# A change to a kernel

A Trainium2 kernel in Tile for eight cores. Each change is traced through the code before it is run; then its result is given, and at the end why.

## The inputs

From the reference program:

~~~python
kernel_name = 'mk_vit_tower_postln_d1_tok_img256_r4_0890c2'
~~~

The reference program's inputs, by name, type and shape, before any split over the cores:

~~~text
x: bfloat16 [128, 64, 64, 64]
L0_tok_ln_q_w: bfloat16 [64]
L0_tok_ln_q_b: bfloat16 [64]
L0_tok_Wq: bfloat16 [64, 64]
L0_tok_ln_kv_w: bfloat16 [64]
L0_tok_ln_kv_b: bfloat16 [64]
L0_tok_Wkv: bfloat16 [128, 64]
L0_tok_proj_w: bfloat16 [64, 64]
L0_tok_proj_b: bfloat16 [64]
L0_attn_w_qkv: bfloat16 [64, 192]
L0_attn_w_proj: bfloat16 [64, 64]
L0_attn_b_proj: bfloat16 [64]
L0_attn_slopes: bfloat16 [8]
L0_ffn_router_w: bfloat16 [8, 64]
L0_ffn_w1: bfloat16 [8, 64, 64]
L0_ffn_b1: bfloat16 [8, 64]
L0_ffn_w2: bfloat16 [8, 64, 64]
L0_ffn_b2: bfloat16 [8, 64]
~~~

## The kernel

This version passes the check below. Lines that stand in the diff are not repeated here, as marked.

~~~python
import concourse.bass as bass
import concourse.tile as tile
from concourse import mybir
F32 = mybir.dt.float32
BF = mybir.dt.bfloat16
AF = mybir.ActivationFunctionType
OP = mybir.AluOpType
AX = mybir.AxisListType
NPAIR = 8
EPS = 1e-5
def input_shard_spec():
    return {"x": (("core_a", "core_b", "hbm"), None, None, None)}
def kernel(tc, ins, outs):
    nc = tc.nc
    V, S, G, T, SY = nc.vector, nc.scalar, nc.gpsimd, nc.tensor, nc.sync
    x = ins["x"]
    out = outs[0]
# ... lines 18 to 35 stand in the diff
        G.memset(idf[:], 0.0)
        G.affine_select(out=idf[:], in_=idf[:], compare_op=OP.not_equal, fill=1.0, base=0,
                        pattern=[[-1, 128]], channel_multiplier=1)
        idb = C([128, 128], BF, "idb")
        V.tensor_copy(idb[:], idf[:])
        onesbd = C([128, 128], BF, "onesbd")
        G.memset(onesbd[:], 0.0)
        G.memset(onesbd[0:64, 0:64], 1.0 / 64)
        G.memset(onesbd[64:128, 64:128], 1.0 / 64)
        cbd = C([128, 128], F32, "cbd")
        V.tensor_sub(cbd[:], idf[:], onesbd[:])
        cbd_b = C([128, 128], BF, "cbd_b")
        V.tensor_copy(cbd_b[:], cbd[:])
        cbd2_b = C([128, 128], BF, "cbd2_b")
        V.tensor_scalar_mul(cbd2_b[:], cbd[:], 2.0)
        poolw = C([128, 128], BF, "poolw")
        V.tensor_scalar_mul(poolw[:], idf[:], 1.0 / 16)
        cdup = C([64, 128], F32, "cdup")
        V.tensor_copy(cdup[:, 0:64], cbd[0:64, 0:64])
        V.tensor_copy(cdup[:, 64:128], cbd[0:64, 0:64])
        hm16 = C([128, 16], F32, "hm16")
        G.memset(hm16[:], 1.0)
        G.affine_select(out=hm16[:], in_=hm16[:], compare_op=OP.is_ge, fill=0.0, base=0,
                        pattern=[[-8, 16]], channel_multiplier=1)
        G.affine_select(out=hm16[:], in_=hm16[:], compare_op=OP.is_ge, fill=0.0, base=7,
                        pattern=[[8, 16]], channel_multiplier=-1)
        hm8 = C([128, 8], F32, "hm8")
        V.tensor_add(hm8[:], hm16[:, 0:8], hm16[:, 8:16])
        hsw = C([128, 2, 32], BF, "hsw")
        G.memset(hsw[:], 0.0)
        stw = C([128, 2, 32], BF, "stw")
        G.memset(stw[:], 0.0)
        for hf in range(2):
# ... lines 69 to 84 stand in the diff
            t = C(shape, BF, name)
            (eng or S).dma_start(out=t[:], in_=ap)
            return t
        names = ["L0_tok_ln_q_w", "L0_tok_ln_q_b", "L0_tok_ln_kv_w", "L0_tok_ln_kv_b", "L0_tok_proj_b", "L0_attn_b_proj"]
        vecs = C([128, 6], BF, "vecs")
        b1raw = C([128, 4], BF, "b1raw")
        with nc.allow_non_contiguous_dma(reason="tiny vectors"):
            for i, nm in enumerate(names):
                for d in range(2):
                    S.dma_start(out=vecs[64 * d:64 * d + 64, i:i + 1], in_=ins[nm].rearrange("(p o) -> p o", o=1))
            S.dma_start(out=b1raw[:], in_=ins["L0_ffn_b1"].rearrange("(a b) f -> (b f) a", b=2))
        vf = C([128, 6], F32, "vf")
        V.tensor_copy(vf[:], vecs[:])
        b1 = C([128, 4], F32, "b1")
        V.tensor_copy(b1[:], b1raw[:])
        lnqw, lnqb, lnkw, lnkb, projb, bproj = [vf[:, i:i + 1] for i in range(6)]
        wkv = load(ins["L0_tok_Wkv"][:, :], [128, 64], "wkv")
        wq = load(ins["L0_tok_Wq"][:, :], [64, 64], "wq")
        prj = load(ins["L0_tok_proj_w"][:, :], [64, 64], "prj")
        wqkv = load(ins["L0_attn_w_qkv"][:, :], [64, 192], "wqkv")
        wpj = load(ins["L0_attn_w_proj"][:, :], [64, 64], "wpj")
        rw = load(ins["L0_ffn_router_w"][:, :], [8, 64], "rw")
        w1r = C([128, 8, 64], BF, "w1r")
        for d in range(2):
            S.dma_start(out=w1r[64 * d:64 * d + 64, :, :], in_=ins["L0_ffn_w1"].rearrange("e c f -> c e f"))
        w2r = C([128, 4, 64], BF, "w2r")
        S.dma_start(out=w2r[:], in_=ins["L0_ffn_w2"].rearrange("(a b) f c -> (b f) a c", b=2))
        b2r = load(ins["L0_ffn_b2"][:, :], [8, 64], "b2r")
        slop = C([128, 8], BF, "slop")
        S.dma_start(out=slop[:], in_=ins["L0_attn_slopes"].rearrange("(o h) -> o h", o=1).to_broadcast([128, 8]))
        nsl = C([128, 8], F32, "nsl")
        V.tensor_scalar_mul(nsl[:], slop[:], -1.0)
        def transpose_sb(src, rows, cols, name, dup=1):
            p = psA.tile([128, 128], BF, name="a", tag="a")
            T.transpose(p[0:cols, 0:rows], src, idb[0:rows, 0:rows])
            t = C([cols, dup * rows], F32, name)
            for d in range(dup):
                V.tensor_copy(t[:, d * rows:(d + 1) * rows], p[0:cols, 0:rows])
            return t
        def blockdiag(dst, ps, c0):
            G.memset(dst, 0.0)
            V.tensor_copy(dst[0:64, 0:64], ps[0:64, c0:c0 + 64])
            V.tensor_copy(dst[64:128, 64:128], ps[64:128, c0:c0 + 64])
        wkvT = transpose_sb(wkv[:], 128, 64, "wkvT")
        wkvTs = C([64, 128], F32, "wkvTs")
        V.tensor_scalar_mul(wkvTs[:], wkvT[:], lnkw[0:64])
        p = pa()
        T.matmul(p[:, 0:128], lhsT=cdup[:], rhs=wkvTs[:], start=True, stop=True)
# ... lines 133 to 139 stand in the diff
        p = pa()
        T.matmul(p[:, 0:64], lhsT=cdup[:], rhs=wqTs[:], start=True, stop=True)
        wq_bd = C([128, 128], BF, "wq_bd")
        blockdiag(wq_bd[:], p, 0)
        p = pa()
        T.matmul(p[:, 0:1], lhsT=wqT[:], rhs=lnqb[0:64], start=True, stop=True)
# ... lines 146 to 158 stand in the diff
        V.tensor_copy(wvTd[:, 64:128], wkvT[:, 64:128])
        T.matmul(p[:, 0:1], lhsT=wvTd[:], rhs=lnkb[0:64], start=True, stop=True)
        bv = C([128, 1], F32, "bv")
        V.tensor_copy(bv[:], p[:, 0:1])
        p = pa()
        T.matmul(p[:, 0:1], lhsT=prjT[:], rhs=bv[0:64], start=True, stop=True)
        cprj = C([128, 1], F32, "cprj")
        V.tensor_add(cprj[:], p[:, 0:1], projb)
        wf = C([64, 192], F32, "wf")
        V.tensor_copy(wf[:], wqkv[:])
        lq_bd = C([128, 128], BF, "lq_bd")
        lk_bd = C([128, 128], BF, "lk_bd")
        lkv_bd = C([128, 256], BF, "lkv_bd")
        p = pa()
        T.matmul(p[:, 0:192], lhsT=idup[:], rhs=wf[:], start=True, stop=True)
        blockdiag(lq_bd[:], p, 0)
# ... lines 175 to 188 stand in the diff
        p = pa()
# ... lines 190 to 223 stand in the diff
            V.tensor_copy(w1p[64 * d:64 * d + 64, d, :, :], w1r[64 * d:64 * d + 64].rearrange("p (a b) f -> p a (b f)", b=2))
        w2c = C([128, 4, 64], BF, "w2c")
        for a in range(4):
            p = psA.tile([128, 128], BF, name="a", tag="a")
            T.transpose(p[0:64, :], w2r[:, a, :], idb[:])
            w2T = C([64, 128], F32, "w2T%d" % a)
            V.tensor_copy(w2T[:], p[0:64, :])
            p2 = pa()
            T.matmul(p2[:, 0:64], lhsT=w2T[:], rhs=cdup[:, 0:64], start=True, stop=True)
            V.tensor_copy(w2c[:, a, :], p2[:, 0:64])
        rwT = transpose_sb(rw[:], 8, 64, "rwT")
        p = pa()
        T.matmul(p[:, 0:8], lhsT=idup[:], rhs=rwT[:], start=True, stop=True)
        rw_bd = C([128, 16], BF, "rw_bd")
        G.memset(rw_bd[:], 0.0)
        V.tensor_copy(rw_bd[0:64, 0:8], p[0:64, 0:8])
        V.tensor_copy(rw_bd[64:128, 8:16], p[64:128, 0:8])
        b2T = transpose_sb(b2r[:], 8, 64, "b2T")
        b2Td = C([64, 2, 16], F32, "b2Td")
        V.memset(b2Td[:], 0.0)
        V.tensor_copy(b2Td[:, 0, 0:8], b2T[:])
        V.tensor_copy(b2Td[:, 1, 8:16], b2T[:])
        b2c = C([16, 2, 64], BF, "b2c")
        for d in range(2):
# ... lines 248 to 483 stand in the diff
~~~

## The check

Each version is built for the chip and then run in the instruction-level simulator with its race detector on. The run must end, and the outputs must be finite and agree with the reference within bounds. A version can fail by a data race, a semaphore race, a deadlock, NaN or inf, wrong values, a read of memory that it has not written, or a refusal by the build. The simulator fills memory that was never written with NaN and refuses most reads of bytes that still belong to an earlier tile. Tile gives a tile its slot at its first write; tiles of one tag take their slots in the order in which the code first writes them, while other ready work may be reordered; a deadlock over slots is found when the kernel is built.

## Change 1, to the kernel above

~~~diff
--- before.py
+++ after.py
@@ -18,18 +18,18 @@
     from contextlib import ExitStack
     with ExitStack() as es:
         cst = es.enter_context(tc.tile_pool(name="cst", bufs=1))
-        xp = es.enter_context(tc.tile_pool(name="xp", bufs=3))
+        xp = es.enter_context(tc.tile_pool(name="xp", bufs=4))
         wk = es.enter_context(tc.tile_pool(name="wk", bufs=2))
         ch = es.enter_context(tc.tile_pool(name="ch", bufs=4))
-        psA = es.enter_context(tc.tile_pool(name="psA", bufs=4, space=bass.MemoryType.PSUM))
+        dr = es.enter_context(tc.tile_pool(name="dr", bufs=2, space=bass.MemoryType.DRAM))
+        psA = es.enter_context(tc.tile_pool(name="psA", bufs=3, space=bass.MemoryType.PSUM))
         psB = es.enter_context(tc.tile_pool(name="psB", bufs=2, space=bass.MemoryType.PSUM))
-        psC = es.enter_context(tc.tile_pool(name="psC", bufs=2, space=bass.MemoryType.PSUM))
+        psH = es.enter_context(tc.tile_pool(name="psH", bufs=1, space=bass.MemoryType.PSUM))
+        psY = es.enter_context(tc.tile_pool(name="psY", bufs=1, space=bass.MemoryType.PSUM))
         def pa(name="a", dt=F32, n=512):
             return psA.tile([128, n], dt, name=name, tag="a")
         def pb(name="b"):
             return psB.tile([128, 512], F32, name=name, tag="b")
-        def pc(name="c"):
-            return psC.tile([128, 512], F32, name=name, tag="c")
         def C(shape, dt, name):
             return cst.tile(shape, dt, name=name)
         idf = C([128, 128], F32, "idf")
@@ -69,16 +69,6 @@
             V.tensor_copy(hsw[:, hf, 16 * hf:16 * hf + 16], hm16[:])
             G.memset(stw[0:64, hf, 16 * hf:16 * hf + 8], 1.0 / 64)
             G.memset(stw[64:128, hf, 16 * hf + 8:16 * hf + 16], 1.0 / 64)
-        bcw = C([128, 2, 128], BF, "bcw")
-        for hf in range(2):
-            tmp = C([128, 4, 32], BF, "bct%d" % hf)
-            V.memset(tmp[:], 0.0)
-            V.tensor_copy(tmp[:, :, 16 * hf:16 * hf + 16], hm16[:].unsqueeze(1).to_broadcast([128, 4, 16]))
-            p = psA.tile([128, 128], BF, name="a", tag="a")
-            T.transpose(p[:], tmp[:].rearrange("p a b -> p (a b)"), idb[:])
-            V.tensor_copy(bcw[:, hf, :], p[:])
-        hmfull = C([128, 8, 256], BF, "hmfull")
-        V.tensor_copy(hmfull[:], hm8[:].unsqueeze(2).to_broadcast([128, 8, 256]))
         hbd = C([128, 128], F32, "hbd")
         V.tensor_copy(hbd[:].rearrange("p (a d) -> p a d", d=8), hm16[:].unsqueeze(2).to_broadcast([128, 16, 8]))
         def load(ap, shape, name, eng=None):
@@ -133,7 +123,10 @@
         wk_bd = C([128, 128], BF, "wk_bd")
         blockdiag(wk_bd[:], p, 0)
         wv_bd = C([128, 128], BF, "wv_bd")
-        blockdiag(wv_bd[:], p, 64)
+        G.memset(wv_bd[:], 0.0)
+        wvv = wv_bd[:].rearrange("p (d i h) -> p i h d", i=2, h=8)
+        for d in range(2):
+            V.tensor_copy(wvv[64 * d:64 * d + 64, d, :, :], p[64 * d:64 * d + 64, 64:128].rearrange("p (h d) -> p h d", d=8))
         wqT = transpose_sb(wq[:], 64, 64, "wqT", dup=2)
         wqTs = C([64, 64], F32, "wqTs")
         V.tensor_scalar(wqTs[:], wqT[:, 0:64], lnqw[0:64], 0.125, op0=OP.mult, op1=OP.mult)
@@ -146,13 +139,20 @@
         bq = C([128, 1], F32, "bq")
         V.tensor_scalar_mul(bq[:], p[:, 0:1], 0.125)
         prjT = transpose_sb(prj[:], 64, 64, "prjT", dup=2)
+        perm = C([64, 128], F32, "perm")
+        V.tensor_copy(perm[:].rearrange("p (d i h) -> p i h d", i=2, h=8),
+                      idf[0:64, 0:64].rearrange("p (h d) -> p h d", d=8).unsqueeze(1).to_broadcast([64, 2, 8, 8]))
+        imk = C([128, 2], F32, "imk")
+        for d in range(2):
+            V.tensor_reduce(out=imk[:, d:d + 1], in_=hm16[:].rearrange("p (a i) -> p i a", i=2)[:, d, :], axis=AX.X, op=OP.add)
         prj_bd = C([128, 128], BF, "prj_bd")
         p = pa()
         idup = C([64, 128], F32, "idup")
         V.tensor_copy(idup[:, 0:64], idf[0:64, 0:64])
         V.tensor_copy(idup[:, 64:128], idf[0:64, 0:64])
-        T.matmul(p[:, 0:64], lhsT=idup[:], rhs=prjT[:, 0:64], start=True, stop=True)
-        blockdiag(prj_bd[:], p, 0)
+        T.matmul(p[:, 0:64], lhsT=perm[:], rhs=prjT[:, 0:64], start=True, stop=True)
+        for d in range(2):
+            V.tensor_scalar_mul(prj_bd[:, 64 * d:64 * d + 64], p[:, 0:64], imk[:, d:d + 1])
         p = pa()
         wvTd = C([64, 128], F32, "wvTd")
         V.tensor_copy(wvTd[:, 0:64], wkvT[:, 64:128])
@@ -175,14 +175,22 @@
         blockdiag(lk_bd[:], p, 64)
         V.tensor_copy(lkv_bd[:, 0:128], lk_bd[:])
         blockdiag(lkv_bd[:, 128:256], p, 128)
+        lqh = C([128, 8, 128], BF, "lqh")
+        hcol = C([128, 8, 128], BF, "hcol")
+        G.memset(hcol[:], 1.0)
+        for pat, bs, in (([[-1, 8], [0, 2], [1, 8], [0, 8]], 0),):
+            G.affine_select(out=hcol[:], in_=hcol[:], compare_op=OP.is_equal, fill=0.0, base=bs, pattern=pat, channel_multiplier=0)
+        V.tensor_mul(lqh[:], lq_bd[:].unsqueeze(1).to_broadcast([128, 8, 128]), hcol[:])
         wvT = transpose_sb(wqkv[:, 128:192], 64, 64, "lwvT", dup=2)
         wpjT = transpose_sb(wpj[:], 64, 64, "wpjT", dup=2)
         p = pa()
         T.matmul(p[:, 0:64], lhsT=wpjT[:], rhs=cdup[:, 0:64], start=True, stop=True)
         wpc = C([128, 64], F32, "wpc")
         V.tensor_copy(wpc[:], p[:, 0:64])
-        wpc_b = C([128, 64], BF, "wpc_b")
-        V.tensor_copy(wpc_b[:], wpc[:])
+        wpc_bd = C([128, 128], BF, "wpc_bd")
+        G.memset(wpc_bd[:], 0.0)
+        for d in range(2):
+            V.tensor_copy(wpc_bd[64 * d:64 * d + 64, 64 * d:64 * d + 64], wpc[64 * d:64 * d + 64, :])
         wpm = C([64, 8, 64], F32, "wpm")
         for h in range(8):
             V.tensor_scalar_mul(wpm[:, h, :], wpc[0:64, :], hm8[0:64, h:h + 1])
@@ -190,34 +198,40 @@
         T.matmul(p[:], lhsT=wvT[:], rhs=wpm[:].rearrange("p a b -> p (a b)"), start=True, stop=True)
         mp = C([128, 512], BF, "mp")
         V.tensor_copy(mp[:], p[:])
-        p = pa()
-        T.matmul(p[:, 0:1], lhsT=cdup[:], rhs=bproj[0:64], start=True, stop=True)
         SC = 8.0 ** -0.5
-        dif = C([128, 128], F32, "dif")
-        G.iota(dif[:], pattern=[[1, 128]], base=0, channel_multiplier=-1, allow_small_or_imprecise_dtypes=True)
-        V.tensor_scalar_max(dif[:], dif[:], 0.0)
-        lm = C([128, 8, 128], F32, "lm")
+        jm = C([128, 1], F32, "jm")
+        G.iota(jm[0:64], pattern=[[0, 1]], base=0, channel_multiplier=1, allow_small_or_imprecise_dtypes=True)
+        G.iota(jm[64:128], pattern=[[0, 1]], base=0, channel_multiplier=1, allow_small_or_imprecise_dtypes=True)
+        irow = C([128, 64], F32, "irow")
+        G.iota(irow[:], pattern=[[1, 64]], base=0, channel_multiplier=0, allow_small_or_imprecise_dtypes=True)
+        dif = C([128, 64], F32, "dif")
+        V.tensor_scalar(dif[:], irow[:], jm[:], 0.0, op0=OP.subtract, op1=OP.max)
+        lm = C([128, 8, 64], F32, "lm")
         for h in range(8):
             S.activation(lm[:, h, :], dif[:], AF.Exp, scale=nsl[:, h:h + 1])
         V.tensor_scalar_mul(lm[:], lm[:], SC)
-        G.affine_select(out=lm[:], in_=lm[:], compare_op=OP.is_ge, fill=0.0, base=0,
-                        pattern=[[0, 8], [1, 128]], channel_multiplier=-1)
+        for d in range(2):
+            G.affine_select(out=lm[64 * d:64 * d + 64], in_=lm[64 * d:64 * d + 64], compare_op=OP.is_ge, fill=0.0, base=0,
+                            pattern=[[0, 8], [1, 64]], channel_multiplier=-1)
         nslp = C([128, 1], F32, "nslp")
         ntmp = C([128, 8], F32, "ntmp")
         V.tensor_mul(ntmp[:], nsl[:], hm8[:])
         V.tensor_reduce(out=nslp[:], in_=ntmp[:], axis=AX.X, op=OP.add)
-        irow = C([128, 128], F32, "irow")
-        G.iota(irow[:], pattern=[[1, 128]], base=0, channel_multiplier=0, allow_small_or_imprecise_dtypes=True)
-        qdt = C([128, 128], F32, "qdt")
+        qdt = C([128, 64], F32, "qdt")
         S.activation(qdt[:], irow[:], AF.Exp, scale=nslp[:])
         V.tensor_scalar_mul(qdt[:], qdt[:], SC)
-        icol = C([128, 1], F32, "icol")
-        G.iota(icol[:], pattern=[[0, 1]], base=128, channel_multiplier=-1, allow_small_or_imprecise_dtypes=True)
-        kdt = C([128, 8], F32, "kdt")
-        S.activation(kdt[:], nsl[:], AF.Exp, scale=icol[:])
-        kdf = C([128, 2, 8, 8], F32, "kdf")
-        for d in range(2):
-            V.tensor_copy(kdf[:, d, :, :], kdt[:].unsqueeze(2).to_broadcast([128, 8, 8]))
+        icol = C([128, 4], F32, "icol")
+        for k, b0 in enumerate((64, 128, 192, 64)):
+            G.iota(icol[:, k:k + 1], pattern=[[0, 1]], base=b0, channel_multiplier=-1, allow_small_or_imprecise_dtypes=True)
+        V.tensor_scalar_max(icol[:], icol[:], 0.0)
+        kdt = C([128, 4, 8], F32, "kdt")
+        for k in range(4):
+            S.activation(kdt[:, k, :], nsl[:], AF.Exp, scale=icol[:, k:k + 1])
+        G.memset(kdt[64:128, 0, :], 0.0)
+        G.memset(kdt[64:128, 3, :], 0.0)
+        kdf = C([128, 4, 16, 8], F32, "kdf")
+        for d in range(2):
+            V.tensor_copy(kdf[:, :, 8 * d:8 * d + 8, :], kdt[:].unsqueeze(3).to_broadcast([128, 4, 8, 8]))
         w1p = C([128, 2, 4, 128], BF, "w1p")
         G.memset(w1p[:], 0.0)
         for d in range(2):
@@ -248,236 +262,323 @@
             p = pa()
             T.matmul(p[0:16, 0:64], lhsT=b2Td[:, d, :], rhs=cdup[:, 0:64], start=True, stop=True)
             V.tensor_copy(b2c[:, d, :], p[0:16, 0:64])
-        ebw = C([16, 2, 4, 2, 64], BF, "ebw")
-        G.memset(ebw[:], 1.0)
-        G.affine_select(out=ebw[:], in_=ebw[:], compare_op=OP.is_equal, fill=0.0, base=0,
-                        pattern=[[-8, 2], [-2, 4], [-1, 2], [0, 64]], channel_multiplier=1)
-        mine = C([128, 16, 128], BF, "mine")
         epsc = C([128, 1], F32, "epsc")
         V.memset(epsc[:], EPS)
+        LNEXP = "natural_log_exp_and_others"
+        xts, sqs, abcs, hps, h2s, cbs = {}, {}, {}, {}, {}, {}
         def rsqrt(out_, in_, tmp, scale=1.0):
             S.activation(tmp, in_, AF.Ln, bias=epsc[:], scale=scale)
             S.activation(out_, tmp, AF.Exp, scale=-0.5)
-        for pr in range(NPAIR):
-            xt = xp.tile([128, 4096], BF, name="xt", tag="xt")
+        def XV(t):
+            return t[:].rearrange("p (ph i pw j) -> p i j ph pw", ph=16, i=4, pw=16, j=4)
+        def gL(pr):
+            xt = xp.tile([128, 4096], BF, name="xt", tag="xt", bufs=3)
             SY.dma_start(out=xt[:], in_=x[2 * pr:2 * pr + 2].rearrange("b c h w -> (b c) (h w)"))
-            xv = xt[:].rearrange("p (ph i pw j) -> p i j ph pw", ph=16, i=4, pw=16, j=4)
-            sq = wk.tile([128, 4096], BF, name="sq", tag="sq")
-            S.activation(sq[:], xt[:], AF.Square)
-            sv = sq[:].rearrange("p (ph i pw j) -> p i j ph pw", ph=16, i=4, pw=16, j=4)
-            pool_ps = pc("pool")
+            sq = xp.tile([128, 4096], BF, name="sq", tag="sq", bufs=2)
+            xts[pr], sqs[pr] = xt, sq
+            for k in range(4):
+                sl = slice(1024 * k, 1024 * k + 1024)
+                G.tensor_mul(sq[:, sl], xt[:, sl], xt[:, sl])
+                yield
+        def chunkmm(dst, lhsT, src, j, first=True, last=True):
+            for i in range(4):
+                T.matmul(dst[:, i * 128:(i + 1) * 128], lhsT=lhsT, rhs=src[:, i, :, 2 * j:2 * j + 2, :],
+                         start=(first and i == 0), stop=(last and i == 3), skip_group_check=True)
+        def gA(pr):
+            xv, sv = XV(xts[pr]), XV(sqs[pr])
+            pl = pa("pl")
             for n in range(16):
-                T.matmul(pool_ps[:, 0:256], lhsT=poolw[:], rhs=xv[:, n // 4, n % 4, :, :], start=(n == 0), stop=(n == 15))
+                T.matmul(pl[:, 0:256], lhsT=poolw[:], rhs=xv[:, n // 4, n % 4, :, :], start=(n == 0), stop=(n == 15), skip_group_check=True)
             pool_f = wk.tile([128, 256], F32, name="pool_f")
-            V.tensor_scalar_add(pool_f[:], pool_ps[:, 0:256], cprj[:])
+            S.activation(pool_f[:], pl[:, 0:256], AF.Identity, bias=cprj[:])
             pool_b = wk.tile([128, 256], BF, name="pool_b")
-            S.copy(pool_b[:], pool_ps[:, 0:256])
-            qst = pc("qst")
+            S.copy(pool_b[:], pl[:, 0:256])
+            hps[pr] = pool_f
+            yield
+            qst = pa("qst")
             T.matmul(qst[:, 0:256], lhsT=cbd_b[:], rhs=pool_b[:], start=True, stop=True)
             qsq = wk.tile([128, 256], BF, name="qsq")
             S.activation(qsq[:], qst[:, 0:256], AF.Square)
-            qvp = pc("qvp")
+            qvp = pa("qvp")
             T.matmul(qvp[:, 0:256], lhsT=onesbd[:], rhs=qsq[:], start=True, stop=True)
             T.matmul(qvp[:, 256:512], lhsT=wq_bd[:], rhs=pool_b[:], start=True, stop=True)
-            qrs = wk.tile([128, 256], F32, name="qrs")
+            qrs = wk.tile([128, 256], F32, name="qrs", bufs=1)
             rsqrt(qrs[:], qvp[:, 0:256], qrs[:])
-            qn = wk.tile([128, 256], F32, name="qn")
+            qn = wk.tile([128, 256], F32, name="qn", bufs=1)
             V.tensor_mul(qn[:], qvp[:, 256:512], qrs[:])
             qb = wk.tile([128, 256], BF, name="qb")
             V.tensor_scalar_add(qb[:], qn[:], bq[:])
+            yield
             mean_ps = pb("mean")
             ex2_ps = pb("ex2")
-            for (dst, src) in ((mean_ps, xv), (ex2_ps, sv)):
-                for j in range(8):
+            for (dst, src, w) in ((mean_ps, xv, stw), (ex2_ps, sv, stw)):
+                for hf in range(2):
                     for i in range(4):
-                        T.matmul(dst[32 * (j % 4):32 * (j % 4) + 32, i * 128:(i + 1) * 128],
-                                 lhsT=stw[:, j // 4, :], rhs=src[:, i, :, 2 * j:2 * j + 2, :],
-                                 start=(j // 4 == 0 and i == 0), stop=(j // 4 == 1 and i == 3), skip_group_check=True)
-            msq = wk.tile([128, 512], F32, name="msq")
+                        for g in range(4):
+                            j = 4 * hf + g
+                            T.matmul(dst[32 * g:32 * g + 32, i * 128:(i + 1) * 128],
+                                     lhsT=w[:, hf, :], rhs=src[:, i, :, 2 * j:2 * j + 2, :],
+                                     start=(hf == 0 and i == 0), stop=(hf == 1 and i == 3), skip_group_check=True)
+                yield
+            msq = wk.tile([128, 512], F32, name="msq", bufs=1)
             S.activation(msq[:], mean_ps[:], AF.Square)
             var = wk.tile([128, 512], F32, name="var")
             V.tensor_sub(var[:], ex2_ps[:], msq[:])
             rst = wk.tile([128, 512], F32, name="rst")
             rsqrt(rst[:], var[:], var[:])
+            yield
             s_ps = pb("s")
-            vs = []
             for j in range(8):
                 kp = pa("kp")
-                for i in range(4):
-                    T.matmul(kp[:, i * 128:(i + 1) * 128], lhsT=wk_bd[:], rhs=xv[:, i, :, 2 * j:2 * j + 2, :],
-                             start=(i == 0), stop=(i == 3), skip_group_check=True)
+                chunkmm(kp, wk_bd[:], xv, j)
                 pkq = ch.tile([128, 16, 32], BF, name="pkq")
                 V.tensor_mul(pkq[:], kp[:].rearrange("p (n q) -> p n q", n=16),
                              qb[:, 32 * j:32 * j + 32].unsqueeze(1).to_broadcast([128, 16, 32]))
                 T.matmul(s_ps[32 * (j % 4):32 * (j % 4) + 32, :], lhsT=hsw[:, j // 4, :],
                          rhs=pkq[:].rearrange("p n q -> p (n q)"), start=(j // 4 == 0), stop=(j // 4 == 1), skip_group_check=True)
-                vp = pa("vp")
-                for i in range(4):
-                    T.matmul(vp[:, i * 128:(i + 1) * 128], lhsT=wv_bd[:], rhs=xv[:, i, :, 2 * j:2 * j + 2, :],
-                             start=(i == 0), stop=(i == 3), skip_group_check=True)
-                vb = ch.tile([128, 512], BF, name="vb", tag="vb", bufs=10)
-                S.copy(vb[:], vp[:])
-                vs.append(vb)
-            ss = wk.tile([128, 512], BF, name="ss")
-            V.tensor_mul(ss[:], s_ps[:], rst[:])
+                yield
+            ss = wk.tile([128, 16, 32], BF, name="ss")
+            V.tensor_mul(ss[:].rearrange("p n q -> p (n q)"), s_ps[:], rst[:])
             mx = wk.tile([128, 32], BF, name="mx")
-            V.tensor_reduce(out=mx[:], in_=ss[:].rearrange("p (n q) -> p q n", n=16), axis=AX.X, op=OP.max)
-            sd = wk.tile([128, 512], BF, name="sd")
-            V.tensor_sub(sd[:].rearrange("p (n q) -> p n q", n=16), ss[:].rearrange("p (n q) -> p n q", n=16),
-                         mx[:].unsqueeze(1).to_broadcast([128, 16, 32]))
-            ee = wk.tile([128, 512], BF, name="ee")
+            V.tensor_reduce(out=mx[:], in_=ss[:].rearrange("p n q -> p q n"), axis=AX.X, op=OP.max)
+            sd = wk.tile([128, 16, 32], BF, name="sd")
+            V.tensor_sub(sd[:], ss[:], mx[:].unsqueeze(1).to_broadcast([128, 16, 32]))
+            yield
+            ee = wk.tile([128, 16, 32], BF, name="ee")
             S.activation(ee[:], sd[:], AF.Exp)
             sm = wk.tile([128, 32], F32, name="sm")
-            V.tensor_reduce(out=sm[:], in_=ee[:].rearrange("p (n q) -> p q n", n=16), axis=AX.X, op=OP.add)
+            V.tensor_reduce(out=sm[:], in_=ee[:].rearrange("p n q -> p q n"), axis=AX.X, op=OP.add)
             rs = wk.tile([128, 32], F32, name="rs")
             V.reciprocal(rs[:], sm[:])
-            er = wk.tile([128, 512], F32, name="er")
-            G.tensor_mul(er[:], ee[:], rst[:])
-            aw = wk.tile([128, 512], BF, name="aw")
-            G.tensor_mul(aw[:].rearrange("p (n q) -> p n q", n=16), er[:].rearrange("p (n q) -> p n q", n=16),
-                         rs[:].unsqueeze(1).to_broadcast([128, 16, 32]))
-            h_ps = pc("h")
+            er = wk.tile([128, 16, 32], F32, name="er", bufs=1)
+            G.tensor_mul(er[:].rearrange("p n q -> p (n q)"), ee[:].rearrange("p n q -> p (n q)"), rst[:])
+            aw = wk.tile([128, 16, 32], BF, name="aw")
+            G.tensor_mul(aw[:], er[:], rs[:].unsqueeze(1).to_broadcast([128, 16, 32]))
+            awd = dr.tile([128, 512], BF, name="awd")
+            SY.dma_start(out=awd[:], in_=aw[:].rearrange("p n q -> p (n q)"))
+            abc = wk.tile([128, 8, 512], BF, name="abc")
+            src = awd[:].rearrange("(a i) t -> i a t", i=16)
+            for d in range(8):
+                SY.dma_start(out=abc[16 * d:16 * d + 16, :, :], in_=src)
+            abcs[pr] = abc
+            yield
+        def gB(pr):
+            xv, abc, pool_f = XV(xts[pr]), abcs[pr], hps[pr]
+            h_ps = psH.tile([128, 512], F32, name="h", tag="h")
+            av = wk.tile([128, 8, 16, 32], BF, name="av", bufs=1)
             for j in range(8):
-                g = j % 4
-                bp = pa("bp")
-                T.matmul(bp[:], lhsT=bcw[32 * g:32 * g + 32, j // 4, :], rhs=aw[32 * g:32 * g + 32, :], start=True, stop=True)
-                av = ch.tile([128, 16, 32], BF, name="av")
-                V.tensor_mul(av[:].rearrange("p n q -> p (n q)"), bp[:], vs[j][:])
-                for n in range(16):
-                    T.matmul(h_ps[:, 32 * j:32 * j + 32], lhsT=prj_bd[:], rhs=av[:, n, :], start=(j == 0 and n == 0),
-                             stop=(j == 7 and n == 15), skip_group_check=True)
-            hf_ = wk.tile([128, 256], F32, name="hf")
-            V.tensor_add(hf_[:], h_ps[:, 0:256], pool_f[:])
+                vp = pa("vp")
+                chunkmm(vp, wv_bd[:], xv, j)
+                V.tensor_mul(av[:, j, :, :].rearrange("p n q -> p (n q)"), vp[:], abc[:, (j % 4) * 2 + j // 4, :])
+                yield
+            for n in range(16):
+                T.matmul(h_ps[:, 0:256].rearrange("p (j q) -> p j q", j=8), lhsT=prj_bd[:], rhs=av[:, :, n, :], start=(n == 0),
+                         stop=(n == 15), skip_group_check=True)
+            hf = wk.tile([128, 256], F32, name="hf", bufs=1)
+            V.tensor_add(hf[:], h_ps[:, 0:256], pool_f[:])
             hhi = wk.tile([128, 256], BF, name="hhi")
-            S.copy(hhi[:], hf_[:])
+            S.copy(hhi[:], hf[:])
             hlo = wk.tile([128, 256], BF, name="hlo")
-            V.scalar_tensor_tensor(hlo[:], in0=hf_[:], scalar=bproj, in1=hhi[:], op0=OP.add, op1=OP.subtract)
+            V.scalar_tensor_tensor(hlo[:], in0=hf[:], scalar=bproj, in1=hhi[:], op0=OP.add, op1=OP.subtract)
+            yield
             qk_ps = pa("qk")
             T.matmul(qk_ps[:, 0:256], lhsT=lq_bd[:], rhs=hhi[:], start=True, stop=True)
             T.matmul(qk_ps[:, 256:512], lhsT=lk_bd[:], rhs=hhi[:], start=True, stop=True)
-            lqk = wk.tile([128, 512], BF, name="lqk")
-            S.copy(lqk[:], qk_ps[:])
-            qdc = wk.tile([128, 128], BF, name="qdc")
-            V.tensor_mul(qdc[:], lqk[:, 128:256], qdt[:])
-            qbd = wk.tile([128, 8, 256], BF, name="qbd")
-            V.tensor_mul(qbd[:], lqk[:, 0:256].unsqueeze(1).to_broadcast([128, 8, 256]), hmfull[:])
+            lk = wk.tile([128, 256], BF, name="lk")
+            S.copy(lk[:], qk_ps[:, 256:512])
+            qdc = wk.tile([128, 3, 64], BF, name="qdc")
+            V.tensor_mul(qdc[:], qk_ps[:, 64:256].rearrange("p (b i) -> p b i", b=3), qdt[:].unsqueeze(1).to_broadcast([128, 3, 64]))
+            yield
             kv_ps = pa("kvp")
-            T.matmul(kv_ps[:, 0:256], lhsT=hhi[:, 0:128], rhs=lkv_bd[:], start=True, stop=True)
-            kdc = wk.tile([128, 128], BF, name="kdc")
-            V.tensor_mul(kdc[:], kv_ps[:, 0:128], kdf[:].rearrange("p a b c -> p (a b c)"))
-            vtk = wk.tile([128, 128], BF, name="vtk")
-            S.copy(vtk[:], kv_ps[:, 128:256])
+            for c in range(2):
+                T.matmul(kv_ps[:, 256 * c:256 * c + 256], lhsT=hhi[:, 128 * c:128 * c + 128], rhs=lkv_bd[:], start=True, stop=True)
+            vtk = wk.tile([128, 2, 128], BF, name="vtk")
+            S.copy(vtk[:], kv_ps[:].rearrange("p (c k) -> p c k", c=2)[:, :, 128:256])
+            kdc = wk.tile([128, 4, 128], BF, name="kdc")
+            V.tensor_mul(kdc[:, 0:3, :], kv_ps[:, 0:128].unsqueeze(1).to_broadcast([128, 3, 128]),
+                         kdf[:, 0:3].rearrange("p k a d -> p k (a d)"))
+            V.tensor_mul(kdc[:, 3, :], kv_ps[:, 256:384], kdf[:, 3].rearrange("p a d -> p (a d)"))
+            yield
             st_ps = pa("st")
-            T.matmul(st_ps[:, 0:128], lhsT=vtk[:], rhs=kdc[:], start=True, stop=True)
-            stm = wk.tile([128, 128], BF, name="stm")
-            V.tensor_mul(stm[:], st_ps[:, 0:128], hbd[:])
+            T.matmul(st_ps[:, 0:384], lhsT=vtk[:, 0, :], rhs=kdc[:, 0:3, :].rearrange("p a b -> p (a b)"), start=True, stop=False, skip_group_check=True)
+            T.matmul(st_ps[:, 256:384], lhsT=vtk[:, 1, :], rhs=kdc[:, 3, :], start=False, stop=True, skip_group_check=True)
+            stm = wk.tile([128, 3, 128], BF, name="stm")
+            V.tensor_mul(stm[:], st_ps[:, 0:384].rearrange("p (b k) -> p b k", b=3), hbd[:].unsqueeze(1).to_broadcast([128, 3, 128]))
             sp_ps = pa("sp")
-            T.matmul(sp_ps[:, 0:64], lhsT=stm[:], rhs=wpc_b[:], start=True, stop=True)
-            spb = wk.tile([128, 128], BF, name="spb")
-            V.memset(spb[:], 0.0)
-            V.tensor_copy(spb[0:64, 0:64], sp_ps[0:64, 0:64])
-            V.tensor_copy(spb[64:128, 64:128], sp_ps[64:128, 0:64])
-            y_ps = pc("y")
-            T.matmul(y_ps[:, 0:256], lhsT=cbd_b[:], rhs=hhi[:], start=True, stop=False, skip_group_check=True)
-            T.matmul(y_ps[:, 0:256], lhsT=cbd_b[:], rhs=hlo[:], start=False, stop=False, skip_group_check=True)
-            T.matmul(y_ps[:, 128:256], lhsT=spb[:], rhs=qdc[:], start=False, stop=False, skip_group_check=True)
-            for im in range(2):
-                r0 = 64 * im
-                for c in range(2):
-                    t0 = 128 * c
+            for b in range(3):
+                T.matmul(sp_ps[:, 128 * b:128 * b + 128], lhsT=stm[:, b, :], rhs=wpc_bd[:], start=True, stop=True)
+            spb = wk.tile([128, 3, 128], BF, name="spb")
+            S.copy(spb[:].rearrange("p a b -> p (a b)"), sp_ps[:, 0:384])
+            yield
+            qbd = wk.tile([128, 8, 256], BF, name="qbd", bufs=1)
+            for hg in range(4):
+                qp = pa("qp")
+                for k in range(2):
+                    T.matmul(qp[:, 256 * k:256 * k + 256], lhsT=lqh[:, 2 * hg + k, :], rhs=hhi[:], start=True, stop=True)
+                S.copy(qbd[:, 2 * hg:2 * hg + 2, :].rearrange("p a b -> p (a b)"), qp[:])
+                yield
+            y = psY.tile([128, 2, 512], F32, name="y", tag="y")
+            for par in range(2):
+                for k, src in enumerate((hhi, hlo)):
+                    T.matmul(y[:, par, 0:128].rearrange("p (b i) -> p b i", b=2), lhsT=cbd_b[:],
+                             rhs=src[:].rearrange("p (b e i) -> p e b i", b=2, e=2)[:, par, :, :], start=(k == 0), stop=False, skip_group_check=True)
+            for b in range(1, 4):
+                T.matmul(y[:, b % 2, 64 * (b // 2):64 * (b // 2) + 64], lhsT=spb[:, b - 1, :], rhs=qdc[:, b - 1, :],
+                         start=False, stop=False, skip_group_check=True)
+            for c in range(2):
+                for im in range(2):
+                    r0 = 64 * im
                     vq_ps = pa("vq")
-                    T.matmul(vq_ps[:], lhsT=hhi[r0:r0 + 64, t0:t0 + 128], rhs=mp[r0:r0 + 64, :], start=True, stop=True)
+                    T.matmul(vq_ps[:], lhsT=hhi[r0:r0 + 64, 128 * c:128 * c + 128], rhs=mp[r0:r0 + 64, :], start=True, stop=True)
                     vq = ch.tile([128, 512], BF, name="vq")
                     S.copy(vq[:], vq_ps[:])
-                    for hg in range(2):
-                        sc_ps = pa("sc")
-                        T.matmul(sc_ps[:], lhsT=lqk[r0:r0 + 64, 256 + t0:256 + t0 + 128],
-                                 rhs=qbd[r0:r0 + 64, 4 * hg:4 * hg + 4, t0:t0 + 128], start=True, stop=True)
-                        pm = ch.tile([128, 4, 128], BF, name="pm")
-                        V.tensor_mul(pm[:].rearrange("p a b -> p (a b)"), sc_ps[:], lm[:, 4 * hg:4 * hg + 4, :].rearrange("p a b -> p (a b)"))
-                        for hh in range(4):
-                            h = 4 * hg + hh
-                            T.matmul(y_ps[r0:r0 + 64, t0:t0 + 128], lhsT=vq[:, 64 * h:64 * h + 64], rhs=pm[:, hh, :],
-                                     start=False, stop=(h == 7 and c == 1), skip_group_check=True)
-            ysq = wk.tile([128, 256], BF, name="ysq")
-            S.activation(ysq[:], y_ps[:, 0:256], AF.Square)
-            yv = pc("yv")
-            T.matmul(yv[:, 0:256], lhsT=onesbd[:], rhs=ysq[:], start=True, stop=True)
-            yrs = wk.tile([128, 256], F32, name="yrs")
-            rsqrt(yrs[:], yv[:, 0:256], yrs[:])
-            h2 = wk.tile([128, 256], F32, name="h2")
-            V.tensor_mul(h2[:], y_ps[:, 0:256], yrs[:])
-            h2h = wk.tile([128, 256], BF, name="h2h")
-            S.copy(h2h[:], h2[:])
-            h2l = wk.tile([128, 256], BF, name="h2l")
-            V.tensor_sub(h2l[:], h2[:], h2h[:])
-            lg_ps = pc("lg")
-            for t in range(2):
-                for k, src in enumerate((h2h, h2l)):
-                    T.matmul(lg_ps[:, 16 * t:16 * t + 16], lhsT=src[:].rearrange("p (q t) -> p t q", t=2)[:, t, :], rhs=rw_bd[:],
-                             start=(t == 0 and k == 0), stop=(t == 1 and k == 1), skip_group_check=True)
-            lg = wk.tile([128, 4, 8], F32, name="lg")
-            V.tensor_copy(lg[:].rearrange("p a b -> p (a b)"), lg_ps[:, 0:32])
-            m8 = wk.tile([128, 4, 8], F32, name="m8")
-            for a in range(4):
+                    sc_ps = pa("sc")
+                    for e in range(2):
+                        b0 = 128 * c + 64 * e
+                        T.matmul(sc_ps[64 * e:64 * e + 64, :], lhsT=lk[r0:r0 + 64, b0:b0 + 64],
+                                 rhs=qbd[r0:r0 + 64, :, b0:b0 + 64], start=True, stop=True)
+                    pm = ch.tile([128, 8, 64], BF, name="pm")
+                    V.tensor_mul(pm[:].rearrange("p a b -> p (a b)"), sc_ps[:], lm[:].rearrange("p a b -> p (a b)"))
+                    for h in range(8):
+                        for e in range(2):
+                            T.matmul(y[r0:r0 + 64, e, 64 * c:64 * c + 64], lhsT=vq[64 * e:64 * e + 64, 64 * h:64 * h + 64],
+                                     rhs=pm[64 * e:64 * e + 64, h, :], start=False, stop=(h == 7 and c == 1), skip_group_check=True)
+                    yield
+            yc = y[:, :, 0:128]
+            ysq = wk.tile([128, 2, 128], BF, name="ysq")
+            S.activation(ysq[:], yc, AF.Square)
+            yv = pa("yv")
+            T.matmul(yv[:, 0:256], lhsT=onesbd[:], rhs=ysq[:].rearrange("p a b -> p (a b)"), start=True, stop=True)
+            yrs = wk.tile([128, 2, 128], F32, name="yrs")
+            rsqrt(yrs[:].rearrange("p a b -> p (a b)"), yv[:, 0:256], yrs[:].rearrange("p a b -> p (a b)"))
+            yield
+            h2 = wk.tile([128, 2, 2, 64], F32, name="h2", bufs=1)
+            V.tensor_mul(h2[:].rearrange("p b e i -> p e b i"), yc.rearrange("p e (b i) -> p e b i", b=2),
+                         yrs[:].rearrange("p e (b i) -> p e b i", b=2))
+            h2f = h2[:].rearrange("p b e i -> p (b e i)")
+            h2h = wk.tile([128, 256], BF, name="h2h", bufs=4)
+            S.copy(h2h[:], h2f)
+            h2l = wk.tile([128, 256], BF, name="h2l", bufs=4)
+            V.tensor_sub(h2l[:], h2f, h2h[:])
+            h2s[pr] = (h2h, h2l)
+            yield
+        def TQ(t):
+            return t[:].rearrange("p (q t) -> p t q", t=2)
+        def gR(u):
+            lg_ps = pa("lg")
+            for k2 in range(2):
+                for t in range(2):
+                    for k, src in enumerate(h2s[2 * u + k2]):
+                        c0 = 32 * k2 + 16 * t
+                        T.matmul(lg_ps[:, c0:c0 + 16], lhsT=TQ(src)[:, t, :], rhs=rw_bd[:],
+                                 start=(c0 == 0 and k == 0), stop=(k2 == 1 and t == 1 and k == 1), skip_group_check=True)
+            lg = wk.tile([128, 8, 8], F32, name="lg")
+            V.tensor_copy(lg[:].rearrange("p a b -> p (a b)"), lg_ps[:, 0:64])
+            m8 = wk.tile([128, 8, 8], F32, name="m8")
+            for a in range(8):
                 V.max(out=m8[:, a, :], in_=lg[:, a, :])
-            sel = wk.tile([128, 4, 8], F32, name="sel")
-            V.tensor_tensor(sel[:], lg[:], m8[:, :, 1:2].to_broadcast([128, 4, 8]), op=OP.is_ge)
-            ld = wk.tile([128, 4, 8], F32, name="ld")
-            V.tensor_sub(ld[:], lg[:], m8[:, :, 0:1].to_broadcast([128, 4, 8]))
-            le = wk.tile([128, 4, 8], F32, name="le")
+            sel = wk.tile([128, 8, 8], F32, name="sel")
+            V.tensor_tensor(sel[:], lg[:], m8[:, :, 1:2].to_broadcast([128, 8, 8]), op=OP.is_ge)
+            ld = wk.tile([128, 8, 8], F32, name="ld")
+            V.tensor_sub(ld[:], lg[:], m8[:, :, 0:1].to_broadcast([128, 8, 8]))
+            yield
+            le = wk.tile([128, 8, 8], F32, name="le")
             S.activation(le[:], ld[:], AF.Exp)
-            z = wk.tile([128, 4], F32, name="z")
+            z = wk.tile([128, 8], F32, name="z")
             V.tensor_reduce(out=z[:], in_=le[:], axis=AX.X, op=OP.add)
-            V.tensor_mul(le[:], le[:], sel[:])
-            den = wk.tile([128, 4], F32, name="den")
-            V.tensor_reduce(out=den[:], in_=le[:], axis=AX.X, op=OP.add)
+            lt = wk.tile([128, 8, 8], F32, name="lt")
+            V.tensor_mul(lt[:], le[:], sel[:])
+            den = wk.tile([128, 8], F32, name="den")
+            V.tensor_reduce(out=den[:], in_=lt[:], axis=AX.X, op=OP.add)
             V.scalar_tensor_tensor(den[:], in0=z[:], scalar=1e-12, in1=den[:], op0=OP.mult, op1=OP.max)
             V.reciprocal(den[:], den[:])
-            cw = wk.tile([128, 4, 8], BF, name="cw")
-            V.tensor_mul(cw[:], le[:], den[:].unsqueeze(2).to_broadcast([128, 4, 8]))
-            ct = wk.tile([16, 2, 128], BF, name="ct")
-            for t in range(2):
-                cp = psA.tile([128, 128], BF, name="a", tag="a")
-                T.transpose(cp[0:16, :], cw[:].rearrange("p (t i) e -> p t (i e)", t=2)[:, t, :], idb[:])
-                V.tensor_copy(ct[:, t, :], cp[0:16, :])
-            o_ps = pc("o")
-            for t in range(2):
-                for k, src in enumerate((h2h, h2l)):
-                    T.matmul(o_ps[:, 128 * t:128 * t + 128], lhsT=src[:].rearrange("p (q t) -> p t q", t=2)[:, t, :], rhs=cbd2_b[:],
-                             start=(t == 0 and k == 0), stop=False, skip_group_check=True)
-                T.matmul(o_ps[:, 128 * t:128 * t + 128], lhsT=ct[:, t, :], rhs=b2c[:].rearrange("p a b -> p (a b)"),
-                         start=False, stop=False, skip_group_check=True)
+            cw = wk.tile([128, 8, 8], BF, name="cw")
+            V.tensor_mul(cw[:], lt[:], den[:].unsqueeze(2).to_broadcast([128, 8, 8]))
+            ct = wk.tile([16, 4, 128], BF, name="ct")
+            cp = psA.tile([128, 4, 128], BF, name="cp", tag="a")
+            for k in range(4):
+                T.transpose(cp[0:16, k, :], cw[:].rearrange("p (k i) e -> p k (i e)", k=4)[:, k, :], idb[:])
+            V.tensor_copy(ct[:], cp[0:16])
+            ctd = dr.tile([16, 512], BF, name="ctd")
+            SY.dma_start(out=ctd[:], in_=ct[:].rearrange("p k q -> p (k q)"))
+            cb = wk.tile([128, 4, 2, 512], BF, name="cb", bufs=1)
+            srcv = ctd[:].rearrange("(i a b) n -> b a i n", i=2, a=4)
+            for e2 in range(2):
+                for im in range(2):
+                    SY.dma_start(out=cb[64 * e2:64 * e2 + 64, :, im, :], in_=srcv[e2, :, im, :].unsqueeze(0).to_broadcast([64, 4, 512]))
+            cbs[u] = (ct, cb)
+            yield
+        def gC(u):
+            ct, cb = cbs[u]
+            o = psY.tile([128, 2, 512], F32, name="o", tag="y")
+            for k2 in range(2):
+                h2h, h2l = h2s[2 * u + k2]
+                for t in range(2):
+                    ob = o[:, k2, 128 * t:128 * t + 128]
+                    for k, src in enumerate((h2h, h2l)):
+                        T.matmul(ob, lhsT=TQ(src)[:, t, :], rhs=cbd2_b[:], start=(t == 0 and k == 0), stop=False, skip_group_check=True)
+                    T.matmul(ob, lhsT=ct[:, 2 * k2 + t, :], rhs=b2c[:].rearrange("p a b -> p (a b)"), start=False, stop=False, skip_group_check=True)
+            S.preload_act_table(AF.Gelu)
             for a in range(4):
-                hp = pa("hp")
-                for im in range(2):
-                    T.matmul(hp[:, 256 * im:256 * im + 256], lhsT=w1p[:, im, a, :],
-                             rhs=h2h[:].rearrange("p (q t) -> p t q", t=2), start=(im == 0), stop=(im == 1), skip_group_check=True)
-                cb_ps = pa("cb")
-                for im in range(2):
-                    T.matmul(cb_ps[:, 256 * im:256 * im + 256], lhsT=ebw[:, im, a, :, :].rearrange("p a b -> p (a b)"),
-                             rhs=ct[:].rearrange("p t q -> p (t q)"), start=(im == 0), stop=(im == 1), skip_group_check=True)
-                ge = ch.tile([128, 512], BF, name="ge")
-                S.activation(ge[:], hp[:], AF.Gelu, bias=b1[:, a:a + 1])
-                gc = ch.tile([128, 2, 2, 128], BF, name="gc")
-                V.tensor_mul(gc[:].rearrange("p a b c -> p (a b c)"), cb_ps[:], ge[:])
-                for im in range(2):
-                    for t in range(2):
-                        T.matmul(o_ps[:, 128 * t + 64 * im:128 * t + 64 * im + 64], lhsT=gc[:, im, t, :], rhs=w2c[:, a, :],
-                                 start=False, stop=(a == 3), skip_group_check=True)
-            osq = wk.tile([128, 256], F32, name="osq")
-            S.activation(osq[:], o_ps[:, 0:256], AF.Square)
-            ov = wk.tile([128, 4], F32, name="ov")
-            V.tensor_reduce(out=ov[:], in_=osq[:].rearrange("p (g c) -> p g c", c=64), axis=AX.X, op=OP.add)
+                for k2 in range(2):
+                    h2h, h2l = h2s[2 * u + k2]
+                    hp = pa("hp")
+                    for im in range(2):
+                        T.matmul(hp[:, 256 * im:256 * im + 256], lhsT=w1p[:, im, a, :], rhs=TQ(h2h), start=True, stop=True)
+                    ge = ch.tile([128, 2, 256], BF, name="ge")
+                    S.activation(ge[:].rearrange("p a b -> p (a b)"), hp[:], AF.Gelu, bias=b1[:, a:a + 1])
+                    gc = ch.tile([128, 2, 2, 128], BF, name="gc")
+                    (V if u == 3 else G).tensor_mul(gc[:].rearrange("p i t q -> p i (t q)"), ge[:], cb[:, a, :, 256 * k2:256 * k2 + 256])
+                    for im in range(2):
+                        for t in range(2):
+                            T.matmul(o[:, k2, 128 * t + 64 * im:128 * t + 64 * im + 64], lhsT=gc[:, im, t, :], rhs=w2c[:, a, :],
+                                     start=False, stop=(a == 3), skip_group_check=True)
+                yield
+            S.preload_act_table_set(LNEXP)
+            osq = wk.tile([128, 2, 256], F32, name="osq", bufs=1)
+            S.activation(osq[:], o[:, :, 0:256], AF.Square)
+            ov = wk.tile([128, 8], F32, name="ov")
+            V.tensor_reduce(out=ov[:], in_=osq[:].rearrange("p k (g c) -> p (k g) c", c=64), axis=AX.X, op=OP.add)
             rsqrt(ov[:], ov[:], ov[:], scale=1.0 / 64)
-            V.tensor_mul(mine[:, 2 * pr:2 * pr + 2, :].rearrange("p i (t c) -> p t i c", t=2),
-                         o_ps[:, 0:256].rearrange("p (t i c) -> p t i c", t=2, i=2),
-                         ov[:].rearrange("p (t i) -> p t i", t=2).unsqueeze(3).to_broadcast([128, 2, 2, 64]))
-        every = C([128, 8, 16 * 128], BF, "every")
-        with tc.collective(replica_groups=[list(range(8))], shared_outs=[every[:]], sems=1) as cc:
-            (recv,) = cc.sems
-            cc.remote_dma_broadcast_einops(every[:], mine[:].rearrange("p a b -> p (a b)"), remote_sem=recv, repeat="R p f -> S p R f")
-            cc.wait_inc(recv, 16, acquire=[every[:]])
-        ov_ = out.rearrange("i (p t) c -> p i (t c)", t=2)
-        for r in range(8):
-            (SY if r % 2 else S).dma_start(out=ov_[:, 16 * r:16 * r + 16, :], in_=every[:, r, :].rearrange("p (a b) -> p a b", b=128))
+            mine = wk.tile([128, 4, 128], BF, name="mine")
+            for k2 in range(2):
+                V.tensor_mul(mine[:, 2 * k2:2 * k2 + 2, :].rearrange("p i (t c) -> p t i c", t=2),
+                             o[:, k2, 0:256].rearrange("p (t i c) -> p t i c", t=2, i=2),
+                             ov[:, 4 * k2:4 * k2 + 4].rearrange("p (t i) -> p t i", t=2).unsqueeze(3).to_broadcast([128, 2, 2, 64]))
+            yield
+            every = wk.tile([128, 8, 4, 128], BF, name="every")
+            with tc.collective(replica_groups=[list(range(8))], shared_outs=[every[:]], sems=1) as cc:
+                (recv,) = cc.sems
+                cc.remote_dma_broadcast_einops(every[:].rearrange("p r a b -> p r (a b)"), mine[:].rearrange("p a b -> p (a b)"),
+                                               remote_sem=recv, repeat="R p f -> S p R f")
+                cc.wait_inc(recv, 16, acquire=[every[:]])
+            ovw = out.rearrange("(r s i) (p t) c -> s r p i (t c)", r=8, s=4, t=2)
+            for r in range(8):
+                (SY if r % 2 or u < 3 else S).dma_start(out=ovw[u, r], in_=every[:, r, :, :])
+            yield
+        def seq(*gs):
+            for g in gs:
+                yield from g
+        def merge(*gs):
+            gs = list(gs)
+            while gs:
+                for g in list(gs):
+                    try:
+                        next(g)
+                    except StopIteration:
+                        gs.remove(g)
+        with tc.manual_schedule(engines={mybir.EngineType.Activation}):
+            S.preload_act_table_set(LNEXP)
+            merge(gL(0))
+            for t in range(NPAIR + 1):
+                gs = []
+                if t < NPAIR:
+                    gs.append(gA(t))
+                if t + 1 < NPAIR:
+                    gs.append(gL(t + 1))
+                if t >= 1:
+                    gs.append(gB(t - 1))
+                if t >= 3 and t % 2 == 1:
+                    gs.append(seq(gR((t - 3) // 2), gC((t - 3) // 2)))
+                merge(*gs)
+            merge(seq(gR(3), gC(3)))
~~~

### Trace

1. Hunks in order.
- Pools: xp to 4, new DRAM pool `dr`, psA 4→3, psC dropped, psH (1) and psY (1) added.
- Constants: bcw and hmfull removed; wv_bd columns permuted; perm and imk added; prj_bd rebuilt; lqh, hcol and wpc_bd added; jm, dif, lm, qdt, icol, kdt and kdf recast from 128-token to 64-token blocks.
- Main body: split into generators gL, gA, gB, gR, gC, merged round-robin under `tc.manual_schedule` for Activation.
- Attention weights and gate weights bounce through DRAM (awd, ctd). y and o become two-bank tiles. One collective becomes four, with `every` and `mine` in wk (bufs=2).

2. PSUM space. psA has 3 banks, psB 2, psH 1, and psY `[128, 2, 512]` F32 is 4 KiB, so 2 banks. That is 8 of 8. The BF `cp` tile is 1 KiB and fits tag a.

3. SBUF space. xt 3×8 KiB plus sq 2×8 is 40. The wk pool holds abc 16, every 16, av 8, cb 8, qbd 4, and the rest about 55, so near 107. ch has five tags of 4×1 KiB, so 20. Constants come to about 32. The total is near 199 KiB against about 208 usable, so it fits.

4. Does the round-robin hold more tiles than slots? In psA each tile is written and consumed inside one yield segment: pl; qst then qvp; kp; vp; st then sp; vq with sc (two live); hp. Three slots suffice. psB is used only by gA; `s` follows msq and var, which empty mean and ex2.

5. psY has one slot shared by y and o across yields. At t=3, gB(2) runs 8 vp rounds, then hf, qk, kv, st, then 4 qp rounds, so y is first written in round 16. gR(0) takes rounds 0–1, gC allocates o in round 2 and reads it last in round 6. They never overlap. At t=5 and t=7 the counts are the same; u=3 runs alone after t=8. No cycle over psY.

6. SBUF slots. At trip t, xt(t+1) is written while xt(t) and xt(t-1) are live: three slots, and xt(t-2) ended in gB at t-1. sq needs t and t+1: two. pool_f and abc need t and t-1: two. h2h has 4 slots; gC(0) at t=3 reads 0 and 1, gB(2) writes 2, and slot 0 recurs only at pair 4 (t=5). cb(0) ends at t=3 and cb(1) starts at t=5. Program order is feasible, and ACT follows it.

7. Dictionary order. gA(t) takes `xts[t]`, set by gL at t-1 (`merge(gL(0))` for 0). gB(t-1) takes abcs from the previous trip. gR(u) at t=2u+3 takes pairs 2u and 2u+1, finished at t=2u+1 and 2u+2. gC follows gR through `seq`.

8. Does the DRAM bounce land on the right rows? aw row is 32(j%4)+16(j//4)+h16, so a=2(j%4)+j//4, matching `abc[:, (j % 4) * 2 + j // 4, :]`. Partition 16d+i receives h16=i. wv_bd columns `(d i h)` put image i, head h, dim d at 16d+8i+h, so both agree. perm row 16d+8i+h selects channel 8h+d; imk tests (p//8)%2, which is i. prj_bd is right.

9. The mean/ex2 loop is reordered to hf, i, g. For each quadrant g, only hf=0, i=0 has start, so the zero region is cleared once per bank × quadrant; later columns overwrite, and hf=1 adds. The Trainium skill's PSUM page gives the region as bank × quadrants written, so g=1 does not clear g=0.

10. hcol: pattern `[[-1, 8], [0, 2], [1, 8], [0, 8]]` covers 8·2·8·8=1024, the element count of `[128, 8, 128]`. In row-major order it keeps head(col)==h. The pattern's rank differs from the tile's; the Trainium skill does not say whether the builder objects. The counts agree.

11. Decay algebra. S1 weights tokens by 64-p with `kdt[64:128, 0, :]` zeroed; S2 by 128-p; S3 by 192-p plus, for chunk 1, 64-p with p≥64 zeroed. qdt is exp(-s·i)·SC for i in 0..63, applied to blocks 1–3. The causal mask is i-p≥0 in each half, with jm restarting at partition 64, provided the channel index is counted from the operand's start.

12. st_ps: the first matmul starts columns 0:384; the second adds on 256:384 with start=False where bits are set. Correct.

13. y. Each bank par starts at k=0 on all 128 partitions. b=1,2,3 go to bank 1 col 0, bank 0 col 64, bank 1 col 64: right for block 2(b//2)+b%2. Could two row tiles meet in one bank? `vq[64 * e:...]` has row tile 64e and writes `y[r0:r0 + 64, e, ...]`, so row tile 0 writes only bank 0 and row tile 64 only bank 1. sc_ps uses one row tile r0 for both e. The rule on different row tiles is kept.

14. Reading `y[:, :, 0:128]` spans two banks; the Trainium skill's advanced page allows one instruction to read several PSUM banks on trn2. h2 is written through `p e b i`, restoring token order. Each V multiply has at most one PSUM input; all G multiplies use SBUF only.

15. Gates. ct column is (2·k2+t)·128+q; cb row i·8+2a+b lands on partition 64b, slice a, image i, matching w1p's `(b f)`. The slice `256 * k2` is right. In hp the second start clears bits only; the first half's data stays.

16. Collectives. Image r·16+4u+2·k2+im matches `(r s i)` with s=u. At u=2, `every` reuses u=0's slot: could a peer write before this core has stored u=0? The page on Tile speaks of ready signals that peers wait for, and `shared_outs=[every[:]]` names the destination. u=0's stores belong to t=3, u=2's collective to t=7. mine's reuse has the same distance. How the recv semaphore is recycled is not printed.

17. ACT tables: the LNEXP preload precedes Ln/Exp; Gelu rounds interleave with gA's Ln and Exp at round 4. The skill's ScalarE page says the back end inserts a load before every activation that needs one, so this costs time, not values.

18. Removed names: bcw, hmfull, ebw, wpc_b, pc and the dead bproj matmul have no remaining printed reader.

19. Weighing: no certain fault was found. Residual doubts are the hcol pattern rank (refusal), the manual schedule calls, and cross-core reuse of `every` (race). The riskiest new access is the remote write into the reused slot of `every`, closed by `shared_outs=[every[:]]` with `acquire=[every[:]]`. The forecast is a pass.

Verdict before the run: it passes the check (chance of passing: 69 in 100).

### Result

The version passed the check.

## Why change 1 passed

A near version deadlocked:

~~~text
concourse.bass_interp.DeadlockException: Deadlock detected!
Tile xt_1093 (needed by I-1094, InstDMACopy from kernel.py::276) is waiting for a slot of tag 'xt' (without tag= or offset=, a tile's tag is its name) of pool 'xp' (bufs=3); all of that tag's slots are held by xt_424, xt_450, xt_655.
Tile h_636 (needed by I-637, InstMatmult from kernel.py::292) is waiting for a slot of tag 'h' (without tag= or offset=, a tile's tag is its name) of pool 'psH' (bufs=1); all of that tag's slots are held by h_431.
If the tiles on a line above must be live at the same time, raise bufs= for their tag or give some of them another tag.
[cut]
~~~

From that version to this one (the hunks that bear on the fault; one other is left out):

~~~diff
--- before.py
+++ after.py
@@ -287,10 +287,12 @@
         def gA(pr):
             xv, sv = XV(xts[pr]), XV(sqs[pr])
-            h_ps = psH.tile([128, 512], F32, name="h", tag="h")
-            hps[pr] = h_ps
+            pl = pa("pl")
             for n in range(16):
-                T.matmul(h_ps[:, 0:256], lhsT=poolw[:], rhs=xv[:, n // 4, n % 4, :, :], start=(n == 0), stop=False, skip_group_check=True)
+                T.matmul(pl[:, 0:256], lhsT=poolw[:], rhs=xv[:, n // 4, n % 4, :, :], start=(n == 0), stop=(n == 15), skip_group_check=True)
+            pool_f = wk.tile([128, 256], F32, name="pool_f")
+            S.activation(pool_f[:], pl[:, 0:256], AF.Identity, bias=cprj[:])
             pool_b = wk.tile([128, 256], BF, name="pool_b")
-            S.copy(pool_b[:], h_ps[:, 0:256])
+            S.copy(pool_b[:], pl[:, 0:256])
+            hps[pr] = pool_f
             yield
             qst = pa("qst")
@@ -362,5 +364,6 @@
             yield
         def gB(pr):
-            xv, abc, h_ps = XV(xts[pr]), abcs[pr], hps[pr]
+            xv, abc, pool_f = XV(xts[pr]), abcs[pr], hps[pr]
+            h_ps = psH.tile([128, 512], F32, name="h", tag="h")
             av = wk.tile([128, 8, 16, 32], BF, name="av", bufs=1)
             for j in range(8):
@@ -370,10 +373,12 @@
                 yield
             for n in range(16):
-                T.matmul(h_ps[:, 0:256].rearrange("p (j q) -> p j q", j=8), lhsT=prj_bd[:], rhs=av[:, :, n, :], start=False,
+                T.matmul(h_ps[:, 0:256].rearrange("p (j q) -> p j q", j=8), lhsT=prj_bd[:], rhs=av[:, :, n, :], start=(n == 0),
                          stop=(n == 15), skip_group_check=True)
+            hf = wk.tile([128, 256], F32, name="hf", bufs=1)
+            V.tensor_add(hf[:], h_ps[:, 0:256], pool_f[:])
             hhi = wk.tile([128, 256], BF, name="hhi")
-            S.activation(hhi[:], h_ps[:, 0:256], AF.Identity, bias=cprj[:])
+            S.copy(hhi[:], hf[:])
             hlo = wk.tile([128, 256], BF, name="hlo")
-            V.scalar_tensor_tensor(hlo[:], in0=h_ps[:, 0:256], scalar=cpb[:], in1=hhi[:], op0=OP.add, op1=OP.subtract)
+            V.scalar_tensor_tensor(hlo[:], in0=hf[:], scalar=bproj, in1=hhi[:], op0=OP.add, op1=OP.subtract)
             yield
             qk_ps = pa("qk")
~~~

The weakest place is the single PSUM slot of `psH` under the new pipelining. In trip t, `merge` starts gA(t) in round 0, ahead of all of gB(t-1). This version pools into `pl = pa("pl")`, which is read out at once. Of the pooled result only the SBUF tile `pool_f` is carried to the next trip, and its tag in `wk` has two slots. `h_ps` is allocated in gB, first written after the eight `vp` rounds and last read by `V.tensor_add(hf[:], h_ps[:, 0:256], pool_f[:])` in the same round. So one h is finished before the next is first written.

The near version wrote h in gA and left it open for gB one trip later. h_636, needed by a matmul, waits for the slot of h_431. h_431 is freed only after gB's matmuls and its hhi and hlo reads, which the code writes later than gA's pooling matmuls. One slot cannot hold both, and gB(t-1) cannot run ahead to free it. From round 1 on, its `vp` tiles come after gA(t)'s `qst` in tag a, and Tile first writes the tiles of one tag in code order. `qst` needs `pool_b`, which is copied from the new h, so the wait closes on itself. The Activation order kept by `tc.manual_schedule` likewise puts that `pool_b` copy ahead of gB's hhi read of the old h.

The xt line is likely a knock-on: three xt tiles stay held while gB cannot advance. The deadlock arose while building, so nothing reached a chip.

The trace in hindsight. In step 19, `acquire=` is what makes this core's later accesses of `every` wait for the count. Step 8's "perm row" is a column of the `[64, 128]` tile and becomes a row only in the matmul's output; its conclusion holds. The outcome was right, but the line that the near version turns on was not tested: step 4 counts psA and psB, step 5 psY, and psH appears only in step 1's list of pools and step 2's bank sum. Step 6 does close the carried value with "pool_f and abc need t and t-1: two".

Recounted: 3+2+1+2 banks make 8. y starts in round 16, and o is last read in round 6. 40+107+20+32 KiB is 199.

The pass settles step 10's doubt about the pattern rank and the manual-schedule doubt for the build. The reuse of `every` in step 16 raised no report in the simulator; on a chip it is not run. Step 16 leaves the recycling of the recv semaphore open because it is not printed.

To carry over. When a loop is split into generators that overlap successive iterations, check for every single-slot pool that a tile's last read comes before the next iteration's first write in merged code order. A value carried across trips needs a slot for each live iteration.
